# A change to a kernel

A Trainium2 kernel in raw Bass. Each change is traced through the code before it is run; then its result is given, and at the end why.

## The kernel

This version passes the check below. Parts that the changes do not touch are left out, as marked.

~~~python
from contextlib import ExitStack
import concourse.bass as bass
from concourse import mybir
F32, I32, U32, BF16 = mybir.dt.float32, mybir.dt.int32, mybir.dt.uint32, mybir.dt.bfloat16
ALU, ACT, AX = mybir.AluOpType, mybir.ActivationFunctionType, mybir.AxisListType
P = 128
EPS = 1e-5
WIN = 128
GT = 4
GE = GT * P
EA_GROUPS = 4
# ... lines 12 to 18 stand in the diff
HALF = GE // 2
NODE_SLOTS = 3
ROW_SLOTS = 4
SMALLEST = 1e-20
def ceil_div(a, b):
    return -(-a // b)
def build(nc, x, src_main, src_tail, dst_main, dst_tail, dst, ea_main, ea_tail, W1, b1, g1, be1, W2, b2, g2, be2, W3, b3, out):
    N, NF = x.shape
    EF, E = ea_tail.shape[0], dst.shape[0]
    L = W1.shape[1]
    D2 = W2.shape[0]
    assert NF == P and L == 2 * P and D2 == NF + L + 1
    KC = D2 // P
# ... lines 32 to 35 left out
    TCOLS = GF * GT + 1
    BN_ = 4 * P
    EW = max(TCOLS, 3 * BN_)
    NH = ceil_div(N, P)
    NPAD = max(N + WIN, NH * P, 12628)
    NB = ceil_div(N, BN_)
    XL = 2
    NXL = ceil_div(NB, XL)
    FULL_S = GF // SG
    NS = FULL_S + 1
    assert GF == SG * FULL_S + 1 and GT * SPAN == P
    GC = ceil_div(GT * NS, P)
    EAU = ceil_div(GF, EA_GROUPS)
    assert NH <= P and KC == 3 and NB >= 2
    RANGE, TURN, SEND, BACK = 1, 3, 5, 9
    def block_nodes(b):
# ... lines 52 to 57 stand in the diff
        return sum(tiles(g) for g in groups_of(s))
    def tiles(g):
# ... lines 60 to 62 left out
    SET_NODES = N * SG * GE
    def first_set(b):
        return max(0, b * BN_ * E // SET_NODES - 2)
    def last_set(b):
        return min(NS, ceil_div((b + 1) * BN_ * E, SET_NODES) + 1) if b < NB - 1 else NS
# ... lines 68 to 85 stand in the diff
    with ExitStack() as ctx:
        def sb(name, shape, dt=F32):
            return ctx.enter_context(nc.sbuf_tensor(name, shape, dt))
        def sem(name):
# ... lines 90 to 101 stand in the diff
            taken[0] += cols
            assert taken[0] <= 2 * NPAD
# ... lines 104 to 107 left out
        assert M_SLOTS >= ROW_SLOTS + 2 and ROW_SLOTS * BN_ <= 2048
# ... lines 109 to 119 left out
        at = 3 * EW
# ... lines 121 to 125 left out
        at += L
        W1c = late[:, at:at + L]
        at += L
        b1_bc = late[:, at:at + L]
        at += L
        ea_t = late[0:EF, at:at + TAIL]
        at += P
        rngT = late[0:2 * GC, at:at + P]
# ... lines 134 to 151 stand in the diff
        totals = mid[:, 0:2 * L]
        pick = mid[:, 2 * L:3 * L].rearrange("p (i q) -> p i q", i=2)
        g1_bc, be1_bc = mid[:, 3 * L:4 * L], mid[:, 4 * L:5 * L]
        slot_s = mid[:, 0:2 * L].rearrange("p (s f) -> p s f", s=2)
        scale_bc = mid[:, 3 * L:5 * L]
        x_n = [late[:, BN_ * i:BN_ * (i + 1)].rearrange("p (t f) -> p t f", t=4) for i in range(NODE_SLOTS)]
        o_n = [late[:, BN_ * (3 + i):BN_ * (4 + i)].rearrange("p (t f) -> p t f", t=4) for i in range(NODE_SLOTS)]
        ident = sb("ident", [P, P])
        iota = sb("iota", [P, P])
        ones = sb("ones", [P, P])
        eps = sb("eps", [P, 1])
        bcol = sb("bcol", [P, 1])
        W1b_bc = early(L)
        sgn = early(L)
# ... lines 166 to 173 stand in the diff
        ln_mv = early(8 * NB).rearrange("p (t s) -> p t s", s=2)
        ln_r = early(4 * NB)
        ln_b = early(4 * NB)
        rng = sb("rng", [P, 2 * GC])
        base_bc = early(GC * P)
        win_bc = early(NS)
        rng_row = early(2 * GC * P, 1)
        win_row = early(3 * NS + 4 + 2 * NB, 1)
# ... lines 182 to 187 left out
        t_col = sb("t_col", [P, 2])
        cnt_s = sb("cnt_s", [NH, 2, P])
        bn2_st = sb("bn2_st", [P, KC, NB, 6])
        bn2_mv = sb("bn2_mv", [P, KC + 1, 2])
        bn2 = sb("bn2", [P, 4, KC + 1])
        fb_hi, fb_lo, fb_eq = sb("fb_hi", [P, GT]), sb("fb_lo", [P, GT]), sb("fb_eq", [P, GT])
        fb_w, fb_t = sb("fb_w", [P, 1]), sb("fb_t", [P, 1])
        psum = ctx.enter_context(nc.psum_tensor("psum", [P, 8, 512], F32))
        ps_m = [psum[:, 2 * i:2 * i + 2, :].rearrange("p a b -> p (a b)") for i in range(2)]
        ps_tot, ps_cnt, ps_col = psum[:, 4, :], psum[:, 5, :], psum[:, 6, :]
# ... lines 198 to 205 stand in the diff
        s_w = sem("s_w")
# ... lines 207 to 238 left out
        s_col = sem("s_col")
        s_cnts = sem("s_cnts")
        s_acol = sem("s_acol")
        s_tcol = sem("s_tcol")
        s_pad = sem("s_pad")
# ... lines 244 to 251 stand in the diff
        s_slotno = sem("s_slotno")
# ... lines 253 to 257 left out
        s_l1 = sem("s_l1")
# ... lines 259 to 264 left out
        s_n0 = sem("s_n0")
        s_n1 = sem("s_n1")
        s_n1s = sem("s_n1s")
        s_bst = sem("s_bst")
        s_v2, s_sd2, s_c2 = sem("s_v2"), sem("s_sd2"), sem("s_c2")
        s_odd = sem("s_odd")
        s_oterm, s_bias = sem("s_oterm"), sem("s_bias")
        s_oddm = sem("s_oddm")
        s_oddr = sem("s_oddr")
# ... lines 274 to 279 left out
        def row_tiles_dma(eng, dram, sbuf, b, to_sbuf, done):
# ... lines 281 to 287 left out
            for d, s in parts:
                eng.dma_start(s if to_sbuf else d, d if to_sbuf else s).then_inc(done, 16)
# ... lines 290 to 298 left out
        def full_and_rest(b):
            tl = tiles_of(b)
            full = sum(1 for q in tl if q[2] == P)
            return ([(0, full, P)] if full else []) + [(q[0], 1, q[2]) for q in tl if q[2] < P]
# ... lines 303 to 310 left out
        def _(sp):
# ... lines 312 to 325 left out
            def load_indices():
# ... lines 327 to 335 left out
                for k in range(GT):
                    row = GT * FULL_S + k
# ... lines 338 to 377 left out
            with sp.If_eq(flag, 0):
                for g in range(NG):
                    if g >= M2_SLOTS:
                        sp.wait_ge(s_l1, g - M2_SLOTS + 1)
                    r, w = rows(g), tiles(g) * L
                    sp.dma_start(m2_s[g % M2_SLOTS][0:r, 0:w], m_d[g, 0:r, 0:w]).then_inc(s_ml[g % M2_SLOTS], 16)
            with sp.Else():
                with sp.Fori(0, GF) as g:
                    sp.wait_ge(fb_free, g + 1)
# ... lines 387 to 393 stand in the diff
                    sp.wait_ge(s_o, b - NODE_SLOTS + 1)
                row_tiles_dma(sp, x, x_n[i], b, True, s_xn[i])
        @block.gpsimd
        def _(pool):
# ... lines 398 to 400 left out
            pool.memset(ident[:, :], 0.0).then_inc(s_const, 1)
# ... lines 402 to 411 left out
            with nc.allow_non_contiguous_dma(reason="a few hundred parameters, once"):
                for v, c in ((g2, g2c), (be2, be2c), (b2, b2c), (W2[NF, :], W2bc)):
                    pool.dma_start(c[:, 0:KC], v[0:KC * P].rearrange("(c p) -> p c", p=P)).then_inc(s_wp, 16)
                    pool.dma_start(c[:, KC:], v[KC * P:].partition_broadcast(P)).then_inc(s_wp, 16)
# ... lines 416 to 428 left out
            for g in range(NG):
# ... lines 430 to 433 left out
                for k in range(tiles(g)):
                    pool.indirect_dma_start(
# ... lines 436 to 444 stand in the diff
            pool.wait_ge(s_T, 1)
            pool.wait_ge(s_col, 1)
# ... lines 447 to 449 left out
            with pool.If_eq(flag, 0):
                for s in range(LAST):
# ... lines 452 to 470 stand in the diff
            for b in range(max(0, NB - NODE_SLOTS), NB):
                pool.wait_ge(s_out[b % NODE_SLOTS], slot_count(b, row_parts, NODE_SLOTS))
        @block.scalar
        def _(act):
# ... lines 475 to 477 left out
            def ln_sqrt(c):
                a, z = chunk_tiles(c)
                act.wait_ge(s_lnmv, c + 1)
                act.activation(ln_r[:, a:z], ln_mv[:, a:z, 1], ACT.Sqrt, bias=eps[:, 0:1]).then_inc(s_lnsd, 1)
            def h_rows(b):
                if b >= ROW_SLOTS:
                    act.wait_ge(s_hT, b - ROW_SLOTS + 1)
                for t, a, r in tiles_of(b):
                    i = 4 * b + t
                    ins = act.activation(h_row[b % ROW_SLOTS][0:r, t, :], x_all[0:r, i, :], ACT.Relu,
                                         bias=ln_b[0:r, i:i + 1], scale=ln_r[0:r, i:i + 1])
                ins.then_inc(s_h, 1)
            def hT_copy(b):
                n = block_nodes(b)
                act.wait_ge(s_hT, b + 1)
                act.activation(hT[b][:, 0:n], psum[:, 6 + b % 2, 0:n], ACT.Copy).then_inc(s_hTs, 1)
# ... lines 494 to 505 left out
            for g in range(NG):
# ... lines 507 to 509 left out
                    act.wait_ge(s_st, g - Q_SLOTS + 1)
# ... lines 511 to 540 stand in the diff
            with act.If_eq(flag, 0):
                def place_slots(s):
                    if s >= 2:
                        act.wait_ge(s_place, s - 1)
                    act.activation(dist[:, s % 2, :], iota[:, 0:WIN], ACT.Abs, bias=off_n[:, s:s + 1]).then_inc(s_dist, 1)
                    act.wait_ge(s_dist, s + 1)
                    if s >= 3:
                        act.wait_ge(s_seg, s - 2)
# ... lines 549 to 555 stand in the diff
                    act.activation(v, v, ACT.Relu, bias=ones[:, 0:1], scale=-1.0).then_inc(s_sel, 1)
                select_slots(0)
                place_slots(0)
                for s in range(LAST):
# ... lines 560 to 591 stand in the diff
        def _(dve):
            steps = [0]
            def step(ins):
                steps[0] += 1
                ins.then_inc(s_v, 1)
                dve.wait_ge(s_v, steps[0])
# ... lines 598 to 608 left out
            def ln_scale(c):
                a, z = 4 * XL * c, min(4 * NB, 4 * XL * (c + 1))
                dve.wait_ge(s_lnsd, c + 1)
                step(dve.reciprocal(ln_r[:, a:z], ln_r[:, a:z]))
# ... lines 613 to 619 stand in the diff
            step(dve.tensor_scalar(sgn[:, :], sgn[:, :], -1.0, None, ALU.add))
            dve.tensor_tensor(g1_bc[:, :], g1_bc[:, :], sgn[:, :], ALU.mult)
            step(dve.scalar_tensor_tensor(b1_bc[:, :], W1b_bc[:, :], bcol[:, 0:1], b1_bc[:, :], ALU.mult, ALU.add))
            dve.tensor_tensor(b1_bc[:, :], b1_bc[:, :], sgn[:, :], ALU.mult)
            dve.tensor_tensor(W1a[:, :], W1a[:, :], sgn[:, :], ALU.mult)
            dve.tensor_tensor(W1c[:, :], W1c[:, :], sgn[:, :], ALU.mult).then_inc(s_sgn, 1)
# ... lines 626 to 650 left out
            def group_destinations():
                dve.wait_ge(s_grp, 16 * (ceil_div(GT * FULL_S, P) + GT))
                step(dve.tensor_copy(grp_f, grp_i))
            def group_range():
                step(dve.tensor_reduce(rng[:, 0:GC], grp_f, AX.X, ALU.min))
                dve.tensor_reduce(rng[:, GC:], grp_f, AX.X, ALU.max).then_inc(s_rng, 1)
            def node_bias():
                dve.wait_ge(s_w, 16 * W_LOADS)
                dve.wait_ge(s_wp, 16 * COLUMN_LOADS)
                dve.scalar_tensor_tensor(b2c[:, :], W2bc[:, :], bcol[:, 0:1], b2c[:, :], ALU.mult, ALU.add).then_inc(s_sgn, 1)
# ... lines 661 to 678 left out
            def turned_ranges():
                dve.wait_ge(s_rngT, 1)
                dve.tensor_copy(rngT[:, :], psum[0:2 * GC, 7, 0:P]).then_inc(s_rngs, 1)
            def windows_of_groups():
# ... lines 683 to 719 left out
                at = FULL_S * SG * GT
                dve.tensor_tensor(dst_f[:, at:at + GT], dst_f[:, at:at + GT], base4[:, FULL_S, :], ALU.subtract)
                dve.tensor_tensor(dst_f[:, at + GT:], dst_f[:, at + GT:], base4[:, FULL_S, GT - 1:], ALU.subtract).then_inc(s_flag, 1)
# ... lines 723 to 735 left out
            for g in range(NG):
# ... lines 737 to 739 left out
                dve.tensor_tensor(m_s[s][0:r, 0:w], ps_m[g % 2][0:r, 0:w], m_s[s][0:r, 0:w], ALU.add).then_inc(s_m, 1)
# ... lines 741 to 747 left out
            dve.reciprocal(cnt_s[:, 1, :], cnt_s[:, 1, :]).then_inc(s_cnts, 1)
# ... lines 749 to 765 left out
            dve.tensor_tensor(bn_row[:, NEGT, :], bn_row[:, C, :], bn_row[:, INV, :], ALU.mult).then_inc(s_row, 1)
            dve.wait_ge(s_row, 1)
            dve.tensor_scalar(ps_T, bn_row[:, NEGT, :], -1.0, None, ALU.mult).then_inc(s_T, 1)
            dve.wait_ge(s_T, 1)
            flag = dve.alloc_register("wide_dve")
            dve.load(flag, wide_i[0:1, 0:1])
            def clip(slot, r, nt):
                v = slot[0:r, 0:nt * L].rearrange("p (k f) -> p k f", f=L)
                return dve.tensor_tensor(v, v, ps_T[0:r, :].unsqueeze(1).to_broadcast([r, nt, L]), ALU.max)
            def columns():
                dve.wait_ge(s_col, 1)
# ... lines 777 to 779 left out
                dve.tensor_scalar(t_col[:, :], cols[:, 2:4], -1.0, None, ALU.mult).then_inc(s_tcol, 1)
# ... lines 781 to 786 stand in the diff
                dve.wait_ge(s_pad, 1)
                dve.wait_ge(s_biasm, 1)
# ... lines 789 to 800 stand in the diff
                    win = sums[:, :, bass.ds(at, WIN)]
                    dve.tensor_tensor(win, win, ps_seg.rearrange("p (h w) -> p h w", h=2), ALU.add).then_inc(s_add, 1)
                for g in range(SG * LAST):
                    if g < NG:
                        s = g % M2_SLOTS
                        dve.wait_ge(s_ml[s], 16 * (g // M2_SLOTS + 1))
                        clip(m2_s[s], rows(g), tiles(g)).then_inc(s_r, 1)
                    if g == 1:
# ... lines 809 to 816 stand in the diff
                def group(g, r, nt, first):
                    dve.wait_ge(fb_ld, (g + 1) * 16)
                    clip(fb_m_s, r, nt).then_inc(fb_m, 1)
                    if first is None:
                        dve.tensor_copy(fb_hi[0:r, 0:nt], dst_hi[0:r, TCOLS - 1:]).then_inc(fb_m, 1)
                        dve.tensor_copy(fb_lo[0:r, 0:nt], dst_lo[0:r, TCOLS - 1:]).then_inc(fb_m, 1)
# ... lines 823 to 828 left out
                    with dve.Fori(0, NH) as w:
# ... lines 830 to 837 left out
                        dve.tensor_scalar(fb_w[:, :], fb_w[:, :], 1.0, None, ALU.add).then_inc(fb_wc, 1)
                        dve.wait_ge(fb_wc, i + 1)
                        dve.wait_ge(fb_pe, i + 1)
                        win = sums[:, :, bass.ds(w * P, P)]
                        dve.tensor_tensor(win, win, psum[:, 0, 0:2 * P].rearrange("p (h w) -> p h w", h=2),
                                          ALU.add).then_inc(fb_add, 1)
                        dve.wait_ge(fb_add, i + 1)
# ... lines 845 to 851 stand in the diff
                group(GF, TAIL, 1, None)
                dve.wait_ge(fb_free, GF + 2)
                dve.memset(fb_t[:, :], 0.0).then_inc(s_B, 1)
# ... lines 855 to 870 stand in the diff
            dve.wait_ge(s_sd2, 1)
            step(dve.reciprocal(bn2[:, 1, :], bn2[:, 0, :]))
# ... lines 873 to 886 stand in the diff
                for t0, m, r in full_and_rest(b):
                    v = o_n[i][0:r, t0:t0 + m, :]
                    ins = dve.tensor_tensor(v, v, b3_bc[0:r, :].unsqueeze(1).to_broadcast([r, m, NF]), ALU.add)
# ... lines 890 to 892 left out
                for t0, m, r in full_and_rest(b):
                    v = o_n[i][0:r, t0:t0 + m, :]
# ... lines 895 to 897 left out
        def _(pe):
# ... lines 899 to 936 left out
            for g in range(NG):
# ... lines 938 to 959 left out
                if g == TURN:
                    pe.wait_ge(s_rng, 1)
                    pe.transpose(psum[0:2 * GC, 7, 0:P], rng[:, :], ident[:, :]).then_inc(s_rngT, 1)
# ... lines 963 to 971 left out
            ins.then_inc(s_col, 1)
            def window(nt, r, slot, sel_k, width, bank_ap, done):
                for k in range(nt):
                    for h in range(2):
                        ins = pe.matmul(bank_ap[:, h * width:(h + 1) * width],
                                        slot[0:r, k * L + h * P:k * L + (h + 1) * P], sel_k(k)[0:r, :],
                                        start=(k == 0 and h == 0), stop=(k == nt - 1), skip_group_check=True)
                ins.then_inc(done, 1)
            def node_bias():
                pe.wait_ge(s_w2, 1)
                for c in range(KC + 1):
                    for h in range(2):
# ... lines 984 to 1015 stand in the diff
            pe.load(flag, wide_i[0:1, 0:1])
            with pe.If_eq(flag, 0):
                def slot_sums(g):
                    s, i = g // SG, g % SG
# ... lines 1020 to 1023 left out
                            pe.wait_ge(s_slot, s - 1)
                    r = rows(g)
# ... lines 1026 to 1032 stand in the diff
                def node_sums(s):
                    pe.wait_ge(s_slot, s + 1)
# ... lines 1035 to 1037 left out
                    for h in range(2):
                        ins = pe.matmul(ps_seg[:, h * WIN:(h + 1) * WIN], slot_s[:, s % 2, h * P:(h + 1) * P],
                                        place[:, s % 3, :], start=True, stop=True)
                    ins.then_inc(s_seg, 1)
                for g in range(SG * LAST):
                    if g < NG:
# ... lines 1044 to 1060 stand in the diff
                        window(GT, P, fb_m_s, lambda k: fb_sel[:, k, :], P, psum[:, 0, :], fb_pe)
                with pe.Fori(0, NH) as w:
# ... lines 1063 to 1075 stand in the diff
                    pe.wait_ge(s_o, b - 3)
# ... lines 1077 to 1083 stand in the diff
    import numpy as np
    import concourse.bacc as bacc
# ... lines 1086 to 1088 left out
    def spread(v):
        whole = full // (SG * GE) * (SG * GE)
        w = v[:whole].reshape((-1, GT, SG, P) + v.shape[1:]).swapaxes(1, 2).reshape((whole,) + v.shape[1:])
        return np.concatenate([w, v[whole:full]])
# ... lines 1093 to 1114 left out
~~~

## The check

Each version is built for the chip and then run in the instruction-level simulator with its race detector on. The run must end, and the outputs must be finite and agree with the reference within bounds. A version can fail by a data race, a semaphore race, a deadlock, NaN or inf, wrong values, a read of memory that it has not written, or a refusal by the build. The simulator fills memory that was never written with NaN and refuses most reads of bytes that still belong to an earlier tile.

## Change 1, to the kernel above

~~~diff
--- before.py
+++ after.py
@@ -12,7 +12,8 @@
 EA_SLOTS = 3
 M_SLOTS = 12
 Q_SLOTS = 3
-M2_SLOTS = 7
+M2_SLOTS = 6
+SEL_SLOTS = 3
 SG = 3
 SPAN = 32
 EB = SG * P
@@ -52,6 +53,8 @@
         return min(BN_, N - b * BN_)
     def tiles_of(b):
         return [(t, b * BN_ + t * P, min(P, N - b * BN_ - t * P)) for t in range(ceil_div(block_nodes(b), P))]
+    def halves(b):
+        return ceil_div(len(tiles_of(b)), 2)
     def groups_of(s):
         return range(s * SG, min(NG, (s + 1) * SG))
     def tiles_of_set(s):
@@ -68,18 +71,22 @@
     due = []
     for b in range(NB):
         due.append(max(last_set(b), due[-1] + 5) if due else last_set(b))
-    LAST = due[-1] + 8
-    INIT, SCALE, ODD = range(3)
-    spread_jobs = sorted([(first_set(b), INIT, b) for b in range(NB)] + [(due[b] - 2, SCALE, b) for b in range(NB)]
-                         + [(due[b] + 3, ODD, b) for b in range(NB)])
-    job_no = {(kind, b): e for e, (_, kind, b) in enumerate(spread_jobs)}
-    jobs_at = {s: [(e, kind, b) for e, (at, kind, b) in enumerate(spread_jobs) if at == s] for s in range(LAST)}
-    general_no = {(kind, b): (b, NB + 2 * b, NB + 2 * b + 1)[kind] for kind in range(3) for b in range(NB)}
-    rows_done = {due[b] + 4: b for b in range(NB)}
+    LAST = due[-1] + 9
+    PRODUCT_STEP = (5, 8, 9, 11, 12, 14, 15, 17, 18)
+    ROW_SET = (3, 6, 6)
+    init_at = {(0, SG)[b] if b < 2 else SG * due[b - 2] + 6: b for b in range(NB)}
+    halves_at = {SG * due[b] - 2 + 3 * h: (b, h) for b in range(NB) for h in range(halves(b))}
+    odd_at = {SG * due[b] + 4 + 3 * k: (b, k) for b in range(NB) for k in range(KC)}
+    product_at = {SG * due[b] + PRODUCT_STEP[u]: (b, u) for b in range(NB) for u in range(3 * KC)}
+    init_set = {g // SG: b for g, b in init_at.items()}
+    scale_set = {due[b]: b for b in range(NB)}
+    rows_done = {due[b] + q: [(b, c) for c in range(KC) if ROW_SET[c] == q] for b in range(NB) for q in ROW_SET}
+    inits_before = {g: sum(at < g for at in init_at) for g in halves_at}
+    scales_before = {g: sum(SG * due[b] < g for b in range(NB)) for g in init_at}
     scaled_at = {due[b] + 3: b for b in range(NB)}
-    product_at = {SG * due[b] + 4 + u: (b, u) for b in range(NB) for u in range(9)}
-    stats_at = {SG * (due[b] + 6) + c: (b, c) for b in range(NB) for c in range(KC)}
-    assert len(product_at) == 9 * NB and len(stats_at) == KC * NB
+    stats_at = {SG * (due[b] + (4, 7, 8)[c]) + 1: (b, c) for b in range(NB) for c in range(KC)}
+    assert len(set(product_at) | set(init_at) | set(odd_at) | set(halves_at)) == (3 * KC + 1 + KC) * NB + len(halves_at)
+    assert len(stats_at) == KC * NB and NB <= SPAN and all(init_set[s] == 0 or s < first_set(init_set[s]) + 2 for s in init_set)
     P1_d = nc.dram_tensor("P1_d", (N, L), F32, kind="Internal").ap()
     m_d = nc.dram_tensor("m_d", (NG, P, GT * L), F32, kind="Internal").ap()
     range_d = nc.dram_tensor("range_d", (2 * GC, P), F32, kind="Internal").ap()
@@ -90,12 +97,18 @@
             return ctx.enter_context(nc.semaphore(name))
         sums = sb("sums", [P, 2, NPAD])
         nodes = sb("nodes", [P, NH * P])
-        late = sb("late", [P, 1024 * M2_SLOTS + 6 * L])
+        late = sb("late", [P, 1024 * M2_SLOTS + 6 * L + SG * P])
+        spare = sb("spare", [P, BN_])
         mid = sb("mid", [P, 5 * L])
         flat = sums[:, :, :].rearrange("p a n -> p (a n)")
         x_all = nodes[:, :].rearrange("p (t f) -> p t f", f=NF)
         hT = [nodes[:, BN_ * b:min(BN_ * b + BN_, NH * P)] for b in range(NB)]
         plane = [sums[:, 0, :], sums[:, 1, :], nodes[:, :]]
+        def n1_rows(c, b):
+            n, c0 = block_nodes(b), b * BN_
+            if c:
+                return plane[c][:, c0:c0 + n]
+            return sums[:, 0, c0 - BN_:c0 - BN_ + n] if b else spare[:, 0:n]
         taken = [1024 * (M_SLOTS + Q_SLOTS + EA_SLOTS)]
         def early(cols, parts=P):
             a = taken[0]
@@ -134,18 +147,19 @@
         at += P
         iota_b = late[:, at:at + P // 2].bitcast(BF16)
         at += P // 2
-        assert at <= 1024 * M2_SLOTS
+        assert at <= 1024 * M2_SLOTS + 6 * L and 3 * EW <= 1024 * M2_SLOTS
         MEAN, EX2, VAR, SD, RS, A = range(6)
         C, INV, NEGT = EX2, VAR, SD
         at = 1024 * M2_SLOTS
         bn_row = late[:, at:at + 6 * L].rearrange("p (s f) -> p s f", f=L)
         m2_s = [late[:, 1024 * i:1024 * i + 1024] for i in range(M2_SLOTS)]
-        sel = late[:, at:at + 2 * SG * P].rearrange("p (s t w) -> p s t w", s=2, w=SPAN)
-        at += 2 * SG * P
+        sel = late[:, at:at + SEL_SLOTS * SG * P].rearrange("p (s t w) -> p s t w", s=SEL_SLOTS, w=SPAN)
+        at += SEL_SLOTS * SG * P
         place = late[:, at:at + 3 * WIN].rearrange("p (s w) -> p s w", s=3)
         at += 3 * WIN
         dist = late[:, at:at + 2 * WIN].rearrange("p (s w) -> p s w", s=2)
-        assert at + 2 * WIN <= 1024 * M2_SLOTS + 6 * L
+        odd_row = late[:, at + 2 * WIN:at + 2 * WIN + P]
+        assert at + 2 * WIN + P <= 1024 * M2_SLOTS + 6 * L + SG * P
         fb_m_s = late[:, 0:1024]
         fb_sel = late[:, 1024:1024 + GT * P].rearrange("p (k w) -> p k w", k=GT)
         assert 1024 + GT * P <= EW
@@ -166,8 +180,8 @@
         W2s = sb("W2s", [P, 3, D2])
         W3s = sb("W3s", [P, KC, NF])
         W3o_bc, b3_bc = sb("W3o_bc", [P, NF]), sb("b3_bc", [P, NF])
-        odd = sb("odd", [P, 4 * NB])
-        odd_sq = sb("odd_sq", [P, 4 * NB])
+        odd = sb("odd", [P, P])
+        odd_col = sb("odd_col", [P, KC, 2 * SPAN - 1])
         odd_sum = sb("odd_sum", [P, 4])
         g2c, be2c, b2c, W2bc = (sb(n, [P, KC + 1]) for n in ("g2c", "be2c", "b2c", "W2bc"))
         ln_st = early(24 * NB).rearrange("p (t s) -> p t s", s=6)
@@ -198,8 +212,9 @@
         ps_sum, ps_sq = psum[:, 0, :], psum[:, 2, :]
         ps_slot = [psum[:, i, 0:L] for i in range(2)]
         ps_seg = psum[:, 2, 0:2 * WIN]
-        ps_bc, ps_odd, ps_bias = psum[:, 3, :], psum[:, 3, 0:4], psum[:, 3, 0:KC + 1]
-        ps_n = [psum[:, 4 + c, :] for c in range(KC)]
+        ps_bc = psum[:, 3, :]
+        ps_odd, ps_bias = psum[:, 6, 0:P], psum[:, 6, 0:KC + 1]
+        ps_n = [psum[:, 4 + i, :] for i in range(2)]
         ps_T = psum[:, 7, 0:L]
         s_const = sem("s_const")
         s_w1 = sem("s_w1")
@@ -244,8 +259,10 @@
         s_w2 = sem("s_w2")
         s_biasm = sem("s_biasm")
         s_b2 = sem("s_b2")
-        s_bc = sem("s_bc")
-        s_used = sem("s_used")
+        s_empty, s_init = sem("s_empty"), sem("s_init")
+        s_inv, s_scale = sem("s_inv"), sem("s_scale")
+        s_oddw = sem("s_oddw")
+        s_oddacc, s_oddrow, s_oddT = sem("s_oddacc"), sem("s_oddrow"), sem("s_oddT")
         s_T = sem("s_T")
         s_ml = [sem(f"s_ml{i}") for i in range(M2_SLOTS)]
         s_r = sem("s_r")
@@ -387,7 +404,7 @@
                     sp.dma_start(fb_m_s, m_d[bass.ds(g, 1), :, :].rearrange("g p w -> p (g w)")).then_inc(fb_ld, 16)
                 sp.wait_ge(fb_free, GF + 1)
                 sp.dma_start(fb_m_s[0:TAIL, 0:L], m_d[GF, 0:TAIL, 0:L]).then_inc(fb_ld, 16)
-            sp.wait_ge(s_n1s, NB)
+            sp.wait_ge(s_n1s, KC * NB)
             for b in range(NB):
                 i = b % NODE_SLOTS
                 if b >= NODE_SLOTS:
@@ -436,9 +453,9 @@
                         out=m_s[s][0:r, k * L:(k + 1) * L], out_offset=None, in_=P1_d,
                         in_offset=bass.IndirectOffsetOnAxis(ap=idx[0:r, GT * g + k:GT * g + k + 1].bitcast(U32), axis=0),
                     ).then_inc(s_gat[s], 16)
-            def scale(b, done):
+            def scale(b):
                 n, c0 = block_nodes(b), b * BN_
-                pool.wait_ge(s_used, done)
+                pool.wait_ge(s_scale, b + 1)
                 v = sums[:, :, c0:c0 + n]
                 pool.tensor_tensor(v, v, scale_bc[:, 0:n].unsqueeze(1).to_broadcast([P, 2, n]), ALU.mult).then_inc(s_n0, 1)
             pool.wait_ge(s_pick, 5)
@@ -452,19 +469,19 @@
                     if s in scaled_at:
                         b = scaled_at[s]
                         pool.wait_ge(s_add, last_set(b))
-                        scale(b, job_no[SCALE, b] + 1)
+                        scale(b)
                     if s >= NS:
                         continue
                     n = tiles_of_set(s)
-                    if s >= 2:
-                        pool.wait_ge(s_l1, (s - 1) * SG)
-                    pool.tensor_tensor(sel[:, s % 2, 0:n, :],
+                    if s >= SEL_SLOTS:
+                        pool.wait_ge(s_l1, (s - SEL_SLOTS + 1) * SG)
+                    pool.tensor_tensor(sel[:, s % SEL_SLOTS, 0:n, :],
                                        dst_f[:, s * SG * GT:s * SG * GT + n].unsqueeze(2).to_broadcast([P, n, SPAN]),
                                        iota[:, 0:SPAN].unsqueeze(1).to_broadcast([P, n, SPAN]), ALU.subtract).then_inc(s_diff, 1)
             with pool.Else():
                 pool.wait_ge(s_B, 1)
                 for b in range(NB):
-                    scale(b, general_no[SCALE, b] + 1)
+                    scale(b)
             for b in range(NB):
                 pool.wait_ge(s_o, b + 1)
                 row_tiles_dma(pool, out, o_n[b % NODE_SLOTS], b, False, s_out[b % NODE_SLOTS])
@@ -511,30 +528,29 @@
                 act.activation(q_s[g % Q_SLOTS][0:r, 0:w], m_s[g % M_SLOTS][0:r, 0:w], ACT.Square).then_inc(s_q, 1)
             act.wait_ge(s_var, 1)
             act.activation(bn_row[:, SD, :], bn_row[:, VAR, :], ACT.Sqrt, bias=eps[:, 0:1]).then_inc(s_sd, 1)
-            def use(no, kind, b):
+            def init_block(b):
                 n, c0 = block_nodes(b), b * BN_
-                act.wait_ge(s_bc, no + 1)
-                if kind == INIT:
-                    for h in range(2):
-                        ins = act.activation(sums[:, h, c0:c0 + n], ps_bc[:, 0:n], ACT.Copy, scale=t_col[:, h:h + 1])
-                elif kind == SCALE:
-                    if b:
-                        act.wait_ge(s_n0, b)
-                    ins = act.activation(scale_bc[:, 0:n], ps_bc[:, 0:n], ACT.Copy)
-                else:
-                    act.wait_ge(s_b2, 1)
-                    for t0, m, r in full_and_rest(b):
-                        ins = act.activation(odd[0:r, 4 * b + t0:4 * b + t0 + m], ps_odd[0:r, t0:t0 + m],
-                                             ACT.Identity, bias=b2c[0:r, KC:])
-                ins.then_inc(s_used, 1)
-            def node_rows(b):
+                act.wait_ge(s_empty, b + 1)
+                act.wait_ge(s_tcol, 1)
+                for h in range(2):
+                    ins = act.activation(sums[:, h, c0:c0 + n], ps_bc[:, 0:n], ACT.Copy, scale=t_col[:, h:h + 1])
+                ins.then_inc(s_init, 1)
+            def scale_rows(b):
+                n = block_nodes(b)
+                act.wait_ge(s_inv, sum(halves(i) for i in range(b + 1)))
+                if b:
+                    act.wait_ge(s_n0, b)
+                act.activation(scale_bc[:, 0:n], ps_bc[:, 0:n], ACT.Copy).then_inc(s_scale, 1)
+            def node_rows(b, c):
                 n, c0 = block_nodes(b), b * BN_
-                act.wait_ge(s_n1, b + 1)
-                for c in range(KC):
-                    ins = act.activation(plane[c][:, c0:c0 + n], ps_n[c][:, 0:n], ACT.Identity, bias=b2c[:, c:c + 1])
-                ins.then_inc(s_n1s, 1)
+                act.wait_ge(s_n1, KC * b + (KC if c else 1))
+                if c:
+                    act.wait_ge(s_oddacc, b + 1)
+                act.wait_ge(s_b2, 1)
+                act.activation(n1_rows(c, b), ps_n[(KC * b + c) % 2][:, 0:n], ACT.Identity, bias=b2c[:, c:c + 1]).then_inc(s_n1s, 1)
             windows_free(act)
-            act.wait_ge(s_tcol, 1)
+            act.wait_ge(s_T, 1)
+            act.wait_ge(s_col, 1)
             flag = act.alloc_register("wide_act")
             act.wait_ge(s_flag, 1)
             act.load(flag, wide_i[0:1, 0:1])
@@ -549,7 +565,7 @@
                     act.activation(place[:, s % 3, :], dist[:, s % 2, :], ACT.Relu,
                                    bias=ones[:, 0:1], scale=-1.0).then_inc(s_place, 1)
                 def select_slots(s):
-                    v = sel[:, s % 2, 0:tiles_of_set(s), :]
+                    v = sel[:, s % SEL_SLOTS, 0:tiles_of_set(s), :]
                     act.wait_ge(s_diff, s + 1)
                     act.activation(v, v, ACT.Abs).then_inc(s_far, 1)
                     act.wait_ge(s_far, s + 1)
@@ -560,32 +576,39 @@
                     if s + 1 < NS:
                         select_slots(s + 1)
                         place_slots(s + 1)
+                    if s in init_set:
+                        init_block(init_set[s])
+                    if s in scale_set:
+                        scale_rows(scale_set[s])
+                    for b, c in rows_done.get(s, []):
+                        node_rows(b, c)
                     if s < NS:
                         act.wait_ge(s_l1, groups_of(s)[-1] + 1)
                         if s >= 2:
                             act.wait_ge(s_seg, s - 1)
                         act.activation(slot_s[:, s % 2, :], ps_slot[s % 2], ACT.Copy).then_inc(s_slot, 1)
-                    for no, kind, b in jobs_at[s]:
-                        use(no, kind, b)
-                    if s in rows_done:
-                        node_rows(rows_done[s])
             with act.Else():
                 for b in range(NB):
-                    use(general_no[INIT, b], INIT, b)
+                    init_block(b)
                 for b in range(NB):
-                    use(general_no[SCALE, b], SCALE, b)
-                    use(general_no[ODD, b], ODD, b)
-                    node_rows(b)
+                    scale_rows(b)
+                    for c in range(KC):
+                        node_rows(b, c)
+            act.wait_ge(s_oddacc, NB)
+            act.activation(odd_row[:, :], ps_odd, ACT.Copy).then_inc(s_oddrow, 1)
+            act.wait_ge(s_oddT, 1)
+            act.activation(odd[:, :], ps_n[0][:, 0:P], ACT.Identity, bias=b2c[:, KC:]).then_inc(s_oddr, 1)
             act.wait_ge(s_v2, 1)
             act.activation(bn2[:, 0, :], bn2_mv[:, :, 1], ACT.Sqrt, bias=eps[:, 0:1]).then_inc(s_sd2, 1)
             act.wait_ge(s_c2, 1)
             for b in range(NB):
                 n, c0 = block_nodes(b), b * BN_
                 for c in range(KC):
-                    ins = act.activation(plane[c][:, c0:c0 + n], plane[c][:, c0:c0 + n], ACT.Relu,
+                    ins = act.activation(n1_rows(c, b), n1_rows(c, b), ACT.Relu,
                                          bias=bn2[:, 3, c:c + 1], scale=bn2[:, 2, c:c + 1])
                 ins.then_inc(s_r2, 1)
                 if b == 0:
+                    act.wait_ge(s_oddr, 1)
                     act.activation(odd[:, :], odd[:, :], ACT.Relu,
                                    bias=bn2[:, 3, KC:], scale=bn2[:, 2, KC:]).then_inc(s_oddr, 1)
         @block.vector
@@ -613,7 +636,7 @@
                 dve.scalar_tensor_tensor(ln_b[:, a:z], ln_mv[:, a:z, 0], -1.0, ln_r[:, a:z],
                                          ALU.mult, ALU.mult).then_inc(s_lnr, 1)
             dve.memset(ln_mv[:, :, :], 0.0)
-            step(dve.memset(odd[:, :], 0.0))
+            step(dve.memset(odd_col[:, :, :], 0.0))
             ln_stats(0)
             dve.wait_ge(s_w1, 16 * W1_LOADS)
             step(dve.tensor_scalar(sgn[:, :], g1_bc[:, :], 0.0, 2.0, ALU.is_ge, ALU.mult))
@@ -781,6 +804,8 @@
                 for h in range(2):
                     ins = dve.tensor_scalar(W2s[:, 1 + h, :], W2s[:, 1 + h, :], a_col[:, h:h + 1], None, ALU.mult)
                 ins.then_inc(s_w2, 1)
+                dve.wait_ge(s_w2, 1)
+                dve.tensor_copy(odd_col[:, :, SPAN - 1:SPAN], W2s[:, :, KC * P:]).then_inc(s_oddw, 1)
             def shift_bias():
                 windows_free(dve)
                 dve.memset(sums[:, :, N:max(N + WIN, NH * P)], 0.0).then_inc(s_pad, 1)
@@ -789,12 +814,12 @@
                 dve.tensor_tensor(b2c[:, :], b2c[:, :], ps_bias, ALU.subtract).then_inc(s_b2, 1)
             def statistics(b, c):
                 n, c0 = block_nodes(b), b * BN_
-                dve.wait_ge(s_n1s, b + 1)
-                dve.bn_stats(bn2_st[:, c, b, :], plane[c][:, c0:c0 + n]).then_inc(s_bst, 1)
+                dve.wait_ge(s_n1s, KC * b + c + 1)
+                dve.bn_stats(bn2_st[:, c, b, :], n1_rows(c, b)).then_inc(s_bst, 1)
             with dve.If_eq(flag, 0):
                 def add_window(s):
                     at = dve.value_load(base_i[0:1, s:s + 1], min_val=0, max_val=N - 1)
-                    dve.wait_ge(s_used, 1 + max(job_no[INIT, b] for b in range(NB) if first_set(b) <= s))
+                    dve.wait_ge(s_init, 1 + max(b for b in range(NB) if first_set(b) <= s))
                     dve.wait_ge(s_seg, s + 1)
                     if s:
                         dve.wait_ge(s_add, s)
@@ -809,8 +834,8 @@
                         columns()
                     if g == 4:
                         shift_bias()
-                    if g % SG == SG - 1 and 0 < g // SG <= NS:
-                        add_window(g // SG - 1)
+                    if g % SG == 0 and 2 <= g // SG <= NS + 1:
+                        add_window(g // SG - 2)
                     if g in stats_at:
                         statistics(*stats_at[g])
             with dve.Else():
@@ -845,7 +870,7 @@
                     dve.memset(fb_t[:, :], 0.0).then_inc(fb_free, 1)
                 columns()
                 shift_bias()
-                dve.wait_ge(s_used, NB)
+                dve.wait_ge(s_init, NB)
                 dve.memset(fb_t[:, :], 0.0).then_inc(fb_free, 1)
                 with dve.Fori(0, GF) as g:
                     group(g, P, GT, 0)
@@ -855,16 +880,17 @@
                 for b in range(NB):
                     for c in range(KC):
                         statistics(b, c)
-            dve.wait_ge(s_used, 3 * NB)
-            step(dve.tensor_tensor(odd_sq[:, :], odd[:, :], odd[:, :], ALU.mult))
-            dve.tensor_reduce(odd_sum[:, 0:1], odd[:, :], AX.X, ALU.add)
-            dve.tensor_reduce(odd_sum[:, 1:2], odd_sq[:, :], AX.X, ALU.add).then_inc(s_odd, 1)
+            dve.wait_ge(s_oddrow, 1)
+            step(dve.tensor_tensor(odd_col[:, :, :].rearrange("p k c -> p (k c)")[:, 0:P], odd_row[:, :], odd_row[:, :], ALU.mult))
+            dve.tensor_reduce(odd_sum[:, 0:1], odd_row[:, :], AX.X, ALU.add)
+            dve.tensor_reduce(odd_sum[:, 1:2], odd_col[:, :, :].rearrange("p k c -> p (k c)")[:, 0:P],
+                              AX.X, ALU.add).then_inc(s_odd, 1)
             dve.wait_ge(s_bst, KC * NB)
             for c in range(KC):
                 dve.bn_aggr(bn2_mv[:, c, :], bn2_st[:, c, :, :].rearrange("p b s -> p (b s)"))
             dve.wait_ge(s_oddm, 1)
             step(dve.tensor_scalar(odd_sum[:, 2:4], psum[:, 3, 0:2], 1.0 / N, None, ALU.mult))
-            dve.tensor_copy(bn2_mv[:, KC, 0:1], odd_sum[:, 2:3])
+            dve.tensor_tensor(bn2_mv[:, KC, 0:1], odd_sum[:, 2:3], b2c[:, KC:], ALU.add)
             step(dve.tensor_tensor(odd_sum[:, 2:3], odd_sum[:, 2:3], odd_sum[:, 2:3], ALU.mult))
             step(dve.tensor_tensor(odd_sum[:, 3:4], odd_sum[:, 3:4], odd_sum[:, 2:3], ALU.subtract))
             dve.tensor_scalar(bn2_mv[:, KC, 1:2], odd_sum[:, 3:4], 0.0, None, ALU.max).then_inc(s_v2, 1)
@@ -873,14 +899,14 @@
             step(dve.tensor_tensor(bn2[:, 2, :], g2c[:, :], bn2[:, 1, :], ALU.mult))
             step(dve.tensor_tensor(bn2[:, 3, :], bn2[:, 2, :], bn2_mv[:, :, 0], ALU.mult))
             dve.tensor_tensor(bn2[:, 3, :], be2c[:, :], bn2[:, 3, :], ALU.subtract).then_inc(s_c2, 1)
-            dve.wait_ge(s_oddr, 1)
+            dve.wait_ge(s_oddr, 2)
             for b in range(NB):
                 i = b % NODE_SLOTS
                 dve.wait_ge(s_n2, b + 1)
                 if b >= NODE_SLOTS:
                     dve.wait_ge(s_out[i], slot_count(b - NODE_SLOTS, row_parts, NODE_SLOTS))
                 for t, _, r in tiles_of(b):
-                    ins = dve.scalar_tensor_tensor(o_n[i][0:r, t, :], W3o_bc[0:r, :], odd[0:r, 4 * b + t:4 * b + t + 1],
+                    ins = dve.scalar_tensor_tensor(o_n[i][0:r, t, :], W3o_bc[0:r, :], odd[0:r, SPAN * t + b:SPAN * t + b + 1],
                                                    psum[0:r, b % 4, t * P:(t + 1) * P], ALU.mult, ALU.add)
                 ins.then_inc(s_oterm, 1)
                 dve.wait_ge(s_oterm, b + 1)
@@ -984,32 +1010,45 @@
                         w = W2s[:, 1 + h, c * P:(c + 1) * P] if c < KC else W2s[:, 1 + h, KC * P:].to_broadcast([P, P])
                         ins = pe.matmul(ps_bias[:, c:c + 1], w, t_col[:, h:h + 1], start=(h == 0), stop=(h == 1))
                 ins.then_inc(s_biasm, 1)
-            def spread(no, kind, b):
-                if no:
-                    pe.wait_ge(s_used, no)
-                else:
-                    pe.wait_ge(s_b2, 1)
-                if kind == ODD:
-                    pe.wait_ge(s_n0, b + 1)
-                    for t, a, r in tiles_of(b):
-                        for k, v in enumerate((nodes, plane[0], plane[1])):
-                            ins = pe.matmul(ps_odd[0:r, t:t + 1], v[:, a:a + r], W2s[:, k, KC * P:], start=(k == 0), stop=(k == 2))
-                else:
-                    pe.wait_ge(s_cnts, 1)
-                    row = cnt_s[:, 0, :] if kind == INIT else cnt_s[:, 1, :]
-                    for t, a, r in tiles_of(b):
-                        ins = pe.matmul(ps_bc[:, t * P:t * P + r], ident[0:NH, 4 * b + t:4 * b + t + 1].to_broadcast([NH, P]),
-                                        row[:, 0:r], start=True, stop=True)
-                ins.then_inc(s_bc, 1)
-            def product(b, u):
-                n, c0, k, c = block_nodes(b), b * BN_, u // KC, u % KC
-                if u == 0 and b:
-                    pe.wait_ge(s_n1s, b)
-                if u == KC:
+            def spread(row, b, t0, nt):
+                for t, _, r in tiles_of(b)[t0:t0 + nt]:
+                    ins = pe.matmul(ps_bc[:, t * P:t * P + r], ident[0:NH, 4 * b + t:4 * b + t + 1].to_broadcast([NH, P]),
+                                    row[:, 0:r], start=True, stop=True)
+                return ins
+            def empty_nodes(b, scaled):
+                pe.wait_ge(s_cnts, 1)
+                if b:
+                    pe.wait_ge(s_init, b)
+                if scaled:
+                    pe.wait_ge(s_scale, scaled)
+                spread(cnt_s[:, 0, :], b, 0, 4).then_inc(s_empty, 1)
+            def inverse_counts(b, h, started):
+                pe.wait_ge(s_init, started)
+                if b:
+                    pe.wait_ge(s_scale, b)
+                spread(cnt_s[:, 1, :], b, 2 * h, 2).then_inc(s_inv, 1)
+            def odd_rows(b, k):
+                pe.wait_ge(s_oddw, 1)
+                pe.wait_ge(s_b2, 1)
+                if k:
                     pe.wait_ge(s_n0, b + 1)
                 v = (nodes, plane[0], plane[1])[k]
-                ins = pe.matmul(ps_n[c][:, 0:n], W2s[:, k, c * P:(c + 1) * P], v[:, c0:c0 + n], start=(k == 0), stop=(k == 2))
-                if u == 3 * KC - 1:
+                for t, a, r in tiles_of(b):
+                    ins = pe.matmul(ps_odd[t * SPAN:(t + 1) * SPAN, 0:r], odd_col[:, k, SPAN - 1 - b:2 * SPAN - 1 - b],
+                                    v[:, a:a + r], start=(b == 0 and k == 0), stop=(b == NB - 1 and k == KC - 1),
+                                    skip_group_check=True)
+                if k == KC - 1:
+                    ins.then_inc(s_oddacc, 1)
+            def product(b, u):
+                n, c0, c, k = block_nodes(b), b * BN_, u // KC, u % KC
+                unit = KC * b + c
+                if k == 0 and unit >= 2:
+                    pe.wait_ge(s_n1s, unit - 1)
+                if u == 1:
+                    pe.wait_ge(s_n0, b + 1)
+                v = (nodes, plane[0], plane[1])[k]
+                ins = pe.matmul(ps_n[unit % 2][:, 0:n], W2s[:, k, c * P:(c + 1) * P], v[:, c0:c0 + n], start=(k == 0), stop=(k == 2))
+                if k == 2:
                     ins.then_inc(s_n1, 1)
             flag = pe.alloc_register("wide_pe")
             pe.wait_ge(s_flag, 1)
@@ -1026,7 +1065,7 @@
                     for k in range(tiles(g)):
                         j = k if g < GF else GT - 1
                         last = g == groups_of(s)[-1] or (g == GF - 1 and k < GT - 1)
-                        ins = pe.matmul(ps_slot[s % 2][j * SPAN:(j + 1) * SPAN, :], sel[0:r, s % 2, i * GT + k, :],
+                        ins = pe.matmul(ps_slot[s % 2][j * SPAN:(j + 1) * SPAN, :], sel[0:r, s % SEL_SLOTS, i * GT + k, :],
                                         m2_s[g % M2_SLOTS][0:r, k * L:(k + 1) * L], start=(i == 0), stop=last,
                                         skip_group_check=True)
                     ins.then_inc(s_l1, 1)
@@ -1044,17 +1083,20 @@
                         slot_sums(g)
                     if g == 2:
                         node_bias()
-                    if g % SG == 0 and 0 < g // SG <= NS:
+                    if g % SG == 1 and 0 < g // SG <= NS:
                         node_sums(g // SG - 1)
+                    if g in init_at:
+                        empty_nodes(init_at[g], scales_before[g])
+                    if g in halves_at:
+                        inverse_counts(*halves_at[g], inits_before[g])
                     if g in product_at:
                         product(*product_at[g])
-                    if g % SG == SG - 1:
-                        for no, kind, b in jobs_at[g // SG]:
-                            spread(no, kind, b)
+                    if g in odd_at:
+                        odd_rows(*odd_at[g])
             with pe.Else():
                 node_bias()
                 for b in range(NB):
-                    spread(general_no[INIT, b], INIT, b)
+                    empty_nodes(b, 0)
                 with pe.Fori(0, GF) as g:
                     with pe.Fori(0, NH) as w:
                         pe.wait_ge(fb_s, g * NH + w + 1)
@@ -1063,13 +1105,18 @@
                     pe.wait_ge(fb_s, w + (GF * NH + 1))
                     window(1, TAIL, fb_m_s, lambda k: fb_sel[:, k, :], P, psum[:, 0, :], fb_pe)
                 for b in range(NB):
-                    spread(general_no[SCALE, b], SCALE, b)
+                    for h in range(halves(b)):
+                        inverse_counts(b, h, NB)
+                    for k in range(KC):
+                        odd_rows(b, k)
                     for u in range(3 * KC):
                         product(b, u)
-                    spread(general_no[ODD, b], ODD, b)
+            pe.wait_ge(s_oddrow, 1)
+            pe.wait_ge(s_n1s, KC * NB)
+            pe.transpose(ps_n[0][:, 0:P], odd_row[:, :], ident[:, :]).then_inc(s_oddT, 1)
             pe.wait_ge(s_odd, 1)
             pe.matmul(psum[:, 3, 0:2], ones[:, :], odd_sum[:, 0:2], start=True, stop=True).then_inc(s_oddm, 1)
-            pe.wait_ge(s_n1s, NB)
+            pe.wait_ge(s_n1s, KC * NB)
             for b in range(NB):
                 pe.wait_ge(s_r2, b + 1)
                 if b >= 4:
@@ -1077,7 +1124,7 @@
                 for t, a, r in tiles_of(b):
                     o = psum[0:r, b % 4, t * P:(t + 1) * P]
                     for c in range(KC):
-                        ins = pe.matmul(o, plane[c][:, a:a + r], W3s[:, c, :], start=(c == 0), stop=(c == KC - 1))
+                        ins = pe.matmul(o, n1_rows(c, b)[:, t * P:t * P + r], W3s[:, c, :], start=(c == 0), stop=(c == KC - 1))
                 ins.then_inc(s_n2, 1)
 def kernel(x, src, dst, edge_attr_64, L0_gnn_u, L0_gnn_W1, L0_gnn_b1, L0_gnn_g1, L0_gnn_be1, L0_gnn_W2,
            L0_gnn_b2, L0_gnn_g2, L0_gnn_be2, L0_gnn_W3, L0_gnn_b3):
~~~

### Trace

**Step 1. Hunks.**
- Constants: `M2_SLOTS` 7 to 6; `SEL_SLOTS = 3`.
- Helper `halves`. The schedule tables are replaced by `init_at`, `halves_at`, `odd_at`, `product_at`, `rows_done` and `stats_at`, with new asserts.
- Memory: `late` resized, `spare` added, `n1_rows`, three `sel` slots, `odd_row`, `odd` [P,P], `odd_col`; `odd_sq` gone.
- PSUM: `ps_odd` and `ps_bias` in bank 6, `ps_n` in banks 4 and 5, `ps_bc` in bank 3.
- Semaphores: `s_bc` and `s_used` replaced by `s_empty`, `s_init`, `s_inv`, `s_scale`; also `s_oddw`, `s_oddacc`, `s_oddrow`, `s_oddT`.
- SP waits `KC * NB`. Pool `scale` waits `s_scale`, and the sel ring has three slots.
- ACT: `init_block`, `scale_rows`, per-unit `node_rows`, odd evacuation.
- DVE: `odd_col` fill, `add_window` one set later, statistics, odd moments.
- PE: `spread` split, `odd_rows`, reordered `product`, transpose of `odd_row`.

**Step 2. Space.** `late` is 6144+1536+384 = 8064 columns. `sel` takes 6144..7296, `place` to 7680, `dist` to 7936, `odd_row` to 8064: exact. SBUF growth is -640+512+189 plus (128-4·NB) minus 4·NB columns. For NB near 20 to 25 that is almost nothing. The early parameters may now reach into `bn_row`'s range. Their last uses are in left-out lines; the visible users (`iota_b`, `rngT`, `ea_t`, `W1c`) belong to phases before `bn_row`.

**Step 3. Is `sel` written over live rows?** Pool waits `s_T` and `s_col` first. ACT writes `place` and `dist` after its new waits on the same two, and `init_block` waits `s_tcol`. Dropping the top-level `s_tcol` wait therefore exposes only writes already covered by these waits.

**Step 4. Rings.** Pool at s=3 waits `s_l1 >= 3`, so set 0 has left slot 0; at s=10 it waits 24, so set 7 has left slot 1. ACT and PE both index `s % SEL_SLOTS`. SP, DVE and PE all use `M2_SLOTS`; load g=6 waits `s_l1 >= 1`.

**Step 5. Bank 3.** `empty_nodes(b)` waits `s_init >= b` and the earlier scales. `inverse_counts` waits `inits_before` and `s_scale >= b`. Could an init fall between two halves? Halves sit at 3·due-2 and 3·due+1, inits at 3·due+6, and due values are at least 5 apart, so no. The second half's `start=True` clears bits, not data, by the Trainium skill's PSUM page, and its columns are disjoint from the first half's. ACT waits for the sum of all halves before reading, so nothing collides.

**Step 6. Bank 6.** `ps_bias` now shares the bank with `ps_col`. `node_bias` waits `s_w2`, incremented after `columns` has used the column values; lines 777-779 are left out. `odd_rows` waits `s_b2`, incremented by the DVE instruction that reads `ps_bias`. That read is closed.

**Step 7. The odd accumulator.** For b=0, k=0, each t starts its own 32-partition quadrant over columns 0:128. Later matmuls accumulate. The slice `SPAN - 1 - b:2 * SPAN - 1 - b` places the nonzero column 31 at local index b: b=0 gives 31:63 index 0; b=12 gives 19:51 index 12; b=24 gives 7:39 index 24. Other rows receive zeros. A short last block leaves some quadrants with no `stop`. Does that spoil the read? `last_mm` has no observable effect on the chip per the skill's PSUM page, and `skip_group_check=True` is set. The simulator's view is a small residue of risk. All 128×128 elements are written by b=0.

**Step 8. Odd values.** `odd_row` has no bias and zero padding, so sum/N is the unbiased mean. `bn2_mv` mean adds `b2c[:, KC:]`, while variance uses the unshifted mean: correct. The transpose puts tile t of block b in column 32t+b, matching `odd[0:r, SPAN * t + b:...]`. The squares go into `odd_col`, 189 columns wide, after `s_oddrow`, which follows `s_oddacc >= NB`; PE no longer reads it. `odd_col`'s fill waits `s_w2` and PE waits `s_oddw`. `s_oddr` is incremented twice by ACT, and DVE waits 2.

**Step 9. `n1_rows` aliasing.** Unit (b,0) overwrites plane 0 of block b-1 (or `spare`). The write waits `s_n1 >= 3b+1`; PE completes in order, so every product and odd read of block b-1 is finished. Block b's plane 0 remains for c=1,2. Units 1 and 2 write plane 1 and `nodes` of block b after `s_n1 >= 3b+3` and `s_oddacc >= b+1`, so neither product nor odd reads remain. ReLU, statistics and the final matmul use the same name; the final slice `t * P:t * P + r` is relative to the block.

**Step 10. Two `ps_n` banks.** Unit 2 waits `s_n1s >= 1`, unit 3 waits 2, unit 37 waits 36. Each frees the bank of unit-2. At the end the transpose into bank 4 waits `s_n1s >= KC * NB`.

**Step 11. Deadlock in the flat branch.** Let D = due[b].
- ACT at set D waits the halves through PE g=3D+1. There `node_sums(D-1)` needs slot copy D-1 and `add_window(D-2)`, which DVE does at g=3D.
- Pool at D+3 waits windows through D-1 at most, done by DVE at g=3D+3. PE first needs `s_n0` at g=3D+7. DVE does not need that step.
- ACT at D+3 waits PE g=3D+9, whose sel was made at D+2. PE at 3D+14 needs unit 0's evacuation at D+3. ACT at D+6 waits PE 3D+18, which needs slot copies only through D+4.
- The next block's unit 3 at 3D+20 or later needs unit (b,1), evacuated in D+6.
- DVE statistics at 3D+13, 3D+22 and 3D+25 all follow those steps.

**Step 12. Init versus window.** `add_window(s)` stands at DVE g=3s+6, after its clip. The assert bounds init's set by first_set+1, i.e. PE g at most 3s+3. No cycle. First trips: init 0 at g=0 needs `s_tcol` from DVE g=1; PE's g=3 init waits for it, while g=1 and g=2 proceed. `shift_bias` at g=4 waits node_bias from g=2. Last trips: `LAST = due[-1] + 9` gives 3·due+26, above 3·due+25; `add_window(NS-1)` is at 3NS+3.

**Step 13. Asserts.** Offsets 5,8,9,…,18, odd 4,7,10, init 6 and next-block halves from 13 are disjoint at spacing 5 and 6. The init assert depends on E/N, whose value is left out. At E/N=16, due 7,12,17 gives init sets 9,14,19 against bounds 10,15,21, so it holds.

**Step 14. General branch.** Inits, `inverse_counts(b, h, NB)`, odd rows, then products match ACT's order; `s_oddacc` precedes units 1 and 2. Bank 3's final matmul follows the last scale read.

**Step 15. Weighing.** No fault is found. The riskiest new access is unit (b,0) over block b-1 of `sums`, closed by `act.wait_ge(s_n1, KC * b + (KC if c else 1))`. Residual doubts are the unseen sizes in the asserts, the early parameters overlapping `bn_row`, and the quadrants without stop. The forecast is a pass.

Verdict before the run: it passes the check (chance of passing: 80 in 100).

### Result

The version passed the check.

## Why change 1 passed

A near version failed with a data race:

~~~text
RaceCondition: Single-core race (core 0)
READ(sums) without proper synchronization with prior op WRITE(sums) which is Activation instruction #619, but this READ is only synchronized with Activation instructions through #616.
Prior Instruction I-10035 : ACT Activation wait:S[s_b2]>=1 out=[dt.float32@sums_set:[[25256, 128], [1, 512]]] in=[dt.float32@psum_set+2048:[[4096, 128], [1, 512]], dt.float32@b2c_set:[[4, 128], [1, 1]], 1, 0] func=ActivationFunctionType.Identity  update:S[s_n1s]++1
[cut]
~~~

From that version to this one (the hunks that bear on the fault; 12 others are left out):

~~~diff
--- before.py
+++ after.py
@@ -97,5 +98,6 @@
         sums = sb("sums", [P, 2, NPAD])
         nodes = sb("nodes", [P, NH * P])
-        late = sb("late", [P, 1024 * M2_SLOTS + 6 * L])
+        late = sb("late", [P, 1024 * M2_SLOTS + 6 * L + SG * P])
+        spare = sb("spare", [P, BN_])
         mid = sb("mid", [P, 5 * L])
         flat = sums[:, :, :].rearrange("p a n -> p (a n)")
@@ -103,4 +105,9 @@
         hT = [nodes[:, BN_ * b:min(BN_ * b + BN_, NH * P)] for b in range(NB)]
         plane = [sums[:, 0, :], sums[:, 1, :], nodes[:, :]]
+        def n1_rows(c, b):
+            n, c0 = block_nodes(b), b * BN_
+            if c:
+                return plane[c][:, c0:c0 + n]
+            return sums[:, 0, c0 - BN_:c0 - BN_ + n] if b else spare[:, 0:n]
         taken = [1024 * (M_SLOTS + Q_SLOTS + EA_SLOTS)]
         def early(cols, parts=P):
@@ -537,7 +544,9 @@
             def node_rows(b, c):
                 n, c0 = block_nodes(b), b * BN_
-                act.wait_ge(s_n1, KC * b + c + 1)
+                act.wait_ge(s_n1, KC * b + (KC if c else 1))
+                if c:
+                    act.wait_ge(s_oddacc, b + 1)
                 act.wait_ge(s_b2, 1)
-                act.activation(plane[c][:, c0:c0 + n], ps_n[(KC * b + c) % 2][:, 0:n], ACT.Identity, bias=b2c[:, c:c + 1]).then_inc(s_n1s, 1)
+                act.activation(n1_rows(c, b), ps_n[(KC * b + c) % 2][:, 0:n], ACT.Identity, bias=b2c[:, c:c + 1]).then_inc(s_n1s, 1)
             windows_free(act)
             act.wait_ge(s_T, 1)
@@ -1029,5 +1038,5 @@
                                     v[:, a:a + r], start=(b == 0 and k == 0), stop=(b == NB - 1 and k == KC - 1),
                                     skip_group_check=True)
-                if b == NB - 1 and k == KC - 1:
+                if k == KC - 1:
                     ins.then_inc(s_oddacc, 1)
             def product(b, u):
@@ -1099,8 +1108,8 @@
                     for h in range(halves(b)):
                         inverse_counts(b, h, NB)
+                    for k in range(KC):
+                        odd_rows(b, k)
                     for u in range(3 * KC):
                         product(b, u)
-                    for k in range(KC):
-                        odd_rows(b, k)
             pe.wait_ge(s_oddrow, 1)
             pe.wait_ge(s_n1s, KC * NB)
~~~

The place most likely to break is where the evacuated unit (b,0) lands. Products are now ordered by output chunk, so when unit (b,0) finishes, units (b,1) and (b,2) must still read `plane[0]` of block b.

The near version evacuated in place: `act.activation(plane[c][:, c0:c0 + n], ...)` after only `s_n1 >= KC * b + c + 1`. Its message names an ACT write to `sums` at offset 0, width 512, from `psum_set+2048`, which is bank 4: unit (0,0) onto block 0 of plane 0. The reader is not named. It is likely the k=1 matmul of unit (0,1), PRODUCT_STEP 12, which has no wait on `s_n1s`. Ordered or not, that matmul would need the old sums.

Here `n1_rows(0, b)` returns `spare` for b=0 and block b-1's columns of plane 0 otherwise. `act.wait_ge(s_n1, KC * b + (KC if c else 1))` means block b-1's products are finished for c=0 and all nine of block b's for c=1 and 2. `s_oddacc >= b + 1`, now incremented per block, covers the odd reads before planes 1 and 2 are overwritten. The general branch now issues `odd_rows` before the products.

The deciding rule comes from the code and the message: a buffer may be overwritten only after its last reader has finished, which here a signal of the reader's engine shows. The simulator pass settles nothing about the chip.

The trace in hindsight. The forecast was right. Step 9 decided it: it followed unit (b,0) into `spare` or block b-1 and closed units 1 and 2 with `s_n1 >= 3b+3` and `s_oddacc >= b+1`. Step 13 is false in one number: "init sets 9,14,19 against bounds 10,15,21". With E/N=16, `first_set(3)` is 16-2=14, so the bound is 16; the assert still holds. Step 11 is also false in one number: unit 2 starts at u=6, and `PRODUCT_STEP[6]` is 15, so PE needs unit 0's evacuation at 3D+15, not 3D+14; the ordering argument is unchanged. The pass settles, for the checked inputs, the asserts, the quadrants without `stop`, and the early parameters near `bn_row`. Steps 2, 6 and 13 leaned on left-out lines or assumed sizes.

To carry over. When accumulation is reordered so one output chunk finishes before the others, check that its evacuation does not overwrite an input that the remaining chunks, or a side product such as `odd_rows`, still read.
